# A change to a kernel

A Trainium2 kernel in raw Bass. Each change is traced through the code before it is run; then its result is given, and at the end why.

## The inputs

From the reference program:

~~~python
kernel_name = 'mk_vit_tower_d1_tok_img1024_r4_007efb'
~~~

The reference program's inputs, by name, type and shape:

~~~text
x: float32 [64, 3, 96, 96]
L0_tok_W: float32 [256, 768]
L0_tok_b: float32 [256]
L0_attn_g1: float32 [256]
L0_attn_b1: float32 [256]
L0_attn_Wa: float32 [256, 256]
L0_attn_ba: float32 [256]
L0_attn_Wb: float32 [256, 256]
L0_attn_bb: float32 [256]
L0_attn_Wc: float32 [256, 256]
L0_attn_bc: float32 [256]
L0_attn_g2: float32 [256]
L0_attn_b2: float32 [256]
L0_attn_W1: float32 [256, 1024]
L0_attn_bm1: float32 [1024]
L0_attn_W2: float32 [1024, 256]
L0_attn_bm2: float32 [256]
L0_ffn_w_q: float32 [256, 2048]
L0_ffn_bn_gamma: float32 [2048]
L0_ffn_bn_beta: float32 [2048]
L0_ffn_keys: float32 [8, 64, 2, 128]
L0_ffn_down_embed: float32 [4096, 256]
L0_ffn_up_embed: float32 [4096, 256]
~~~

## The kernel

This version passes the check below. Parts that the changes do not touch are left out, as marked.

~~~python
from contextlib import ExitStack
import numpy as np
import concourse.bass as bass
from concourse import mybir
ALU = mybir.AluOpType
ACT = mybir.ActivationFunctionType
AX_X = mybir.AxisListType.X
F32 = mybir.dt.float32
F16 = mybir.dt.float16
BF16 = mybir.dt.bfloat16
U32 = mybir.dt.uint32
U16 = mybir.dt.uint16
P = 128
IMAGES, SEQ, DIM, PATCH = 64, 36, 256, 768
TOKENS = IMAGES * SEQ
TILES = TOKENS // P
HALVES = 2
BT = 3
BLK = BT * P
BPH = TILES // HALVES // BT
HT = BT * BPH
DC = DIM // P
KC = PATCH // P
HID = 1024
HC = HID // P
HEADS, NKEYS, TOPK = 8, 64, 8
PH = 2 * HEADS
QC = PH * P
PICKS = HEADS * TOPK
EA, EB = 128, 32
GB = 2
GT = GB * P
NBLK = TOKENS // GT
FOLD_AT, SIM_AT, TURN_FIRST, GATE, LAST_SIM = 7, 14, 5, 8, 14
PRE, MID = 10, 13
SHIFT, GROUP = 4, 4
GROUPS = EB // GROUP
RING, RING_MORE = 6, 2
AHEAD = 8
BQ = EB // 2
PAIRS = P // 2
UNIT = 16
X_SCALE = 2.0 ** 11
W_SCALE = 2.0 ** 15
EPS = 1e-5
EXPONENT = 0x7F800000
STEPS = [("Y", 0), ("Y", 1), ("Y", 2), ("tG", 0), ("tG", 1), ("G", 0), ("G", 1), ("tG", 2), ("C", 0), ("G", 2),
         ("tM", 0), ("Ma", 0), ("C", 1), ("Mb", 0), ("C", 2), ("tM", 1), ("Ma", 1), ("tM", 2), ("Mb", 1), ("tF", 0),
         ("T", 0), ("Ma", 2), ("S", 0), ("Mb", 2), ("R", 0), ("tF", 1), ("R", 1), ("tF", 2), ("R", 2)]
INSIDE = {("tG", 0): ("Y", 2, 1), ("C", 1): ("Ma", 0, 4), ("C", 2): ("Mb", 0, 1), ("tM", 1): ("Mb", 0, 2)}
ROW_STEPS = [("Y", 0), ("Y", 1), ("Y", 2), ("G", 0), ("C", 0), ("G", 1), ("G", 2), ("C", 1), ("C", 2),
             ("M", 0), ("M", 1), ("M", 2)]
def numbered(*kinds):
    order = [s for s in STEPS if s[0] in kinds]
    return {s: n for n, s in enumerate(order)}, len(order)
ROW_USE, ROW_USES = numbered("Y", "Mb", "S")
COL_USE, COL_USES = numbered("tG", "tM", "tF", "C")
COLS_USE, COLS_USES = numbered("tG", "tM")
FREE_USE, FREES = numbered("tF", "C")
PART_PRODUCTS = [(w, x, c) for c in range(DC) for w, x in ((0, 0), (0, 1), (1, 0))]
COL_PRODUCTS = [(x, v, c) for x, v in ((0, 0), (0, 1), (1, 0)) for c in range(DC)]
OUT_USE = {}
_n = 0
for _s in STEPS:
    if _s[0] in ("G", "Ma"):
        OUT_USE[_s] = _n
        _n += 3 * DC if _s[0] == "G" else HC
OUT_USES = _n
OB = 3
assert OUT_USES % OB == 0
def vit_tower_kernel(nc, t):
    ctx = ExitStack()
    with ctx:
        def sem(name):
            return ctx.enter_context(nc.semaphore(name))
        def sb(name, shape, dt=F32):
            return ctx.enter_context(nc.sbuf_tensor(name, shape, dt))
        ps = ctx.enter_context(nc.psum_tensor("ps", [P, 8, 512], F32))
        ident = sb("ident", [P, P])
        row_exp = sb("row_exp", [P, PICKS])
        neg_half = sb("neg_half", [P, PH])
        ARENA, FIRST_END, TABLE = 37888, 37376, EB * DC * EA
        arena = sb("arena", [P, FIRST_END + SHIFT * DC * EA + TABLE])
        table_in = arena[:, FIRST_END:FIRST_END + TABLE].rearrange("p (b n) -> p b n", b=EB)
        down_parts = arena[:, FIRST_END + SHIFT * DC * EA:].bitcast(F16) \
            .rearrange("p (b h n) -> p b h n", b=EB, h=2)
        at = [0]
        def carve(*shape, dt=F32):
            n = int(np.prod(shape)) // (1 if dt == F32 else 2)
            v = arena[:, at[0]:at[0] + n]
            at[0] += n
# ... lines 92 to 209 left out
        score = sb("score", [P, HEADS, TOPK])
        pick = sb("pick", [P, HEADS, TOPK], U16)
        places = sb("places", [P, 2, PICKS, 2], U16)
        exps_in = sb("exps_in", [P, PICKS])
        exps = sb("exps", [P, PICKS])
        norm_z = sb("norm_z", [P, HEADS])
        inv_z = sb("inv_z", [P, HEADS])
        keys_xy = sb("keys_xy", [P, 2, PICKS], F16)
        upper = sb("upper", [P, PICKS], F16)
        picks = sb("picks", [P, 2, 3, 2, PICKS])
# ... lines 220 to 227 left out
        def small(*shape):
            n = int(np.prod(shape))
            v = spare_words[:, small_at[0]:small_at[0] + n]
            small_at[0] += n
            assert small_at[0] <= RING_MORE * 512
            return v.rearrange("p (a b) -> p a b", a=shape[0]) if len(shape) == 2 else v
# ... lines 234 to 248 left out
        def ring_slot(i, r, ch):
            return ring[((2 * i + r) * 8 + ch) % RING].rearrange("p (b t) -> p b t", t=16)
        up_store = nc.dram_tensor("up_parts_dram", (P, EB, 2, DIM), F16, kind="Internal").ap()
        def row_slot(j):
            return ps[:, j // 2, (j % 2) * DIM:(j % 2) * DIM + DIM]
        def back_slot(j):
            return ps[:, 2 + j // 2, (j % 2) * DIM:(j % 2) * DIM + DIM]
        def col_slot(c):
            return ps[:, 2 + c, 0:BLK]
        def out_slot(n):
            return ps[:, 4 + n % OB, 0:BLK]
        def weight_slot(m):
            return row_slot(3)[:, 0:P] if m else out_slot(0)[:, 0:P]
# ... lines 262 to 325 left out
        s_sims = sem("sims_in_sbuf")
        s_simsf = sem("sims_in_sbuf_free")
        s_b6 = sem("turn_bank_free")
        s_ones = sem("selector_ready")
        s_d = sem("down_ready")
        s_a = sem("acts_ready")
        s_ex = sem("scores_ready")
        s_em = sem("exponents_ready")
        s_e = sem("exps_ready")
        s_pk = sem("picks_ready")
        s_v = sem("picks_turned")
        s_tv = sem("turned_in_sbuf")
        s_vf = sem("turned_free")
        s_oh = sem("onehots_ready")
        s_g = sem("spread_ready")
        s_gf = sem("spread_multiplied")
        s_hi = sem("product_first_parts_ready")
        s_lo = sem("product_parts_ready")
        s_o = sem("expert_out_ready")
# ... lines 345 to 348 left out
        def _(sp):
# ... lines 350 to 358 left out
            for k in range(BPH):
                sp.wait_ge(s_row, BT * (ROW_USE["Y", k] + 1))
                if k == 0:
                    for j in range(BT):
                        sp.dma_start(patches[:, k, j], t["patches"][BPH, :, j]).then_inc(s_first_patch[j], 16)
                else:
                    sp.dma_start(patches[:, k], t["patches"][BPH + k]).then_inc(s_patch[k], 16)
            def store_rows(hf, k):
                sp.wait_ge(s_xn, hf * BPH + k + 1)
                sp.dma_start(t["resid"][:, (hf * BPH + k) * BT:(hf * BPH + k + 1) * BT, :], embed[:, k]) \
                    .then_inc(s_sp1[k], 16)
                sp.wait_ge(s_colf, hf * FREES + FREE_USE["tF", k] + 2)
                sp.dma_start(t["feat"][:, :, (hf * BPH + k) * BLK:(hf * BPH + k + 1) * BLK], feat[:, k]) \
                    .then_inc(s_sp2[k], 16)
# ... lines 373 to 391 left out
            for k in range(BPH):
                sp.wait_ge(s_sp2[k], 16 * (HALVES + 1))
                sp.wait_ge(s_sp1[k], 16 * (HALVES + 1))
            for r in range(2):
                sp.dma_start(res_row[r], t["resid"][:, r, :]).then_inc(s_res[r], 16)
            def block2(i, par, last):
                for r in range(2):
                    T = 2 * i + r
                    sp.wait_ge(s_of, T + 3)
                    sp.dma_start(t["out"][:, bass.ds(T, 1) if not isinstance(T, int) else slice(T, T + 1), :],
                                 res_row[r].unsqueeze(1)).then_inc(s_st[r], 16)
                    if not last:
                        sp.wait_ge(s_st[r], 16 * i + 16)
                        sp.dma_start(res_row[r].unsqueeze(1),
                                     t["resid"][:, bass.ds(T + 2, 1) if not isinstance(T, int) else slice(T + 2, T + 3), :]) \
                            .then_inc(s_res[r], 16)
            def load2(i, par):
                sp.wait_ge(s_sim, 2 * GB * (i - 1))
                off = i * GT
                sp.dma_start(feat2[:, par], t["feat"][:, :, bass.ds(off, GT) if not isinstance(i, int) else slice(off, off + GT)]) \
                    .then_inc(s_f2[par], 16)
            for i in range(2):
# ... lines 414 to 425 left out
        def _(pool):
            chain = [0]
            def link(ins):
                chain[0] += 1
                ins.then_inc(s_pool, 1)
                pool.wait_ge(s_pool, chain[0])
            link(pool.memset(ident[:, :], 0.0))
            pool.affine_select(out=ident[:, :], in_=ident[:, :], compare_op=ALU.not_equal, fill=1.0,
                               base=0, pattern=[[-1, P]], channel_multiplier=1).then_inc(s_const, 1)
            pool.memset(exps[:, :], 1.0)
            pool.memset(row_exp[:, :], float(np.exp(1.0))).then_inc(s_const, 1)
            pool.memset(neg_half[:, :], -0.5).then_inc(s_const, 1)
            pool.iota(iota8[:, :], pattern=[[1, TOPK]], base=0, channel_multiplier=0,
                      allow_small_or_imprecise_dtypes=True).then_inc(s_const, 1)
            pool.iota(iota_row[:, :], pattern=[[1, EA]], base=0, channel_multiplier=0,
                      allow_small_or_imprecise_dtypes=True).then_inc(s_const, 1)
            pool.wait_ge(s_const, 5)
            def rstd_step(n):
                pool.wait_ge(s_var, n)
                pool.tensor_tensor(rstd[:, :], var_eps[:, :], neg_half[:, 0:BT], ALU.pow).then_inc(s_rstd, 1)
            for hf in range(HALVES):
                nv = [0]
                per_v = 4 * BPH
                def rstd_next():
                    nv[0] += 1
                    rstd_step(hf * per_v + nv[0])
                def centre(k):
                    pool.wait_ge(s_xn, hf * BPH + k + 1)
                    if k == 0:
                        pool.wait_ge(s_rowf, (hf * ROW_USES + ROW_USE["S", 0] + 2) * BT)
                    pool.tensor_tensor(centred[:, k], normed[:, k],
                                       shift.unsqueeze(1).to_broadcast([P, BT, DIM]), ALU.subtract) \
                        .then_inc(s_cen, 1)
                def base(k):
                    pool.wait_ge(s_h2, hf * BPH + BPH)
                    a = resid[:, k]
                    pool.tensor_tensor(a, a, embed[:, k], ALU.add).then_inc(s_pool, 1)
                    pool.wait_ge(s_pool, hf * BPH + k + 1 + chain[0])
                    pool.tensor_tensor(a, a, mlp_bias.unsqueeze(1).to_broadcast([P, BT, DIM]), ALU.add) \
                        .then_inc(s_base, 1)
                for kind, k in ROW_STEPS:
# ... lines 467 to 482 left out
                assert nv[0] == per_v
            for p0, p1, v in ((0, P, 0.0), (0, 1, 1.0), (32, 33, 1.0), (64, 65, 1.0)):
                pool.memset(part_ones[p0:p1, :], v).then_inc(s_ones, 1)
                pool.wait_ge(s_ones, {0: 1, 32: 3, 64: 4}[p0] + (p1 == 1))
            pool.wait_ge(s_fhi, 1)
            pool.tensor_tensor(feat_first[:, 1, :], feat2[:, 0].rearrange("p c n -> p (c n)"),
                               feat_first[:, 0, :], ALU.subtract).then_inc(s_fsplit, 1)
            pool.wait_ge(s_b, 4)
            pool.tensor_tensor(q_scale[:, :], q_vare[:, :], neg_half[:, :], ALU.pow).then_inc(s_bpool, 1)
            def exps_step(T):
                pool.wait_ge(s_ex, T + 1)
                later = score[:, :, 1:TOPK]
                e_in = exps_in[:, :].rearrange("p (h k) -> p h k", h=HEADS)[:, :, 1:TOPK]
                pool.tensor_tensor(e_in, later, score[:, :, 0:1].to_broadcast([P, HEADS, TOPK - 1]),
                                   ALU.subtract).then_inc(s_em, 1)
                pool.wait_ge(s_em, T + 1)
                pool.tensor_tensor(exps[:, :].rearrange("p (h k) -> p h k", h=HEADS)[:, :, 1:TOPK],
                                   row_exp[:, 0:HEADS * (TOPK - 1)].rearrange("p (h k) -> p h k", h=HEADS), e_in,
                                   ALU.pow).then_inc(s_e, 1)
            def split_features(i, parts, par):
                pool.wait_ge(s_fhi, i + 1)
                pool.tensor_tensor(parts[:, 1, :], feat2[:, par].rearrange("p c n -> p (c n)"),
                                   parts[:, 0, :], ALU.subtract).then_inc(s_fsplit, 1)
            def product_rests(i, par, r):
                for ch in range(8):
                    pool.wait_ge(s_hi, (2 * i + r) * 8 + ch + 1)
                    at = r * P + ch % 2 * PAIRS + ch // 2 * UNIT
                    pool.tensor_tensor(act_parts[:, par, :, at:at + 16, 1],
                                       ring_slot(i, r, ch),
                                       act_parts[:, par, :, at:at + 16, 0], ALU.subtract).then_inc(s_lo, 1)
            def block_rests(i, par):
                product_rests(i, par, 0)
                exps_step(2 * i + 2)
                product_rests(i, par, 1)
                if i + 2 < NBLK:
                    split_features(i + 2, feat_parts[par], par)
                exps_step(2 * i + 3)
            split_features(1, feat_parts[1], 1)
            exps_step(0)
            exps_step(1)
            for i in range(NBLK - 1):
                block_rests(i, i % 2)
            product_rests(NBLK - 1, 0, 0)
            product_rests(NBLK - 1, 0, 1)
        @block.scalar
        def _(act):
            act.dma_start(col_par[:, :, :], t["col_par"]).then_inc(s_colpar, 16)
            loads = [("tok_b", tok_bias), ("pos", pos_row), ("mlp_b2", mlp_bias)]
            for name, dst in loads:
                act.dma_start(dst, t[name].to_broadcast([P, DIM])).then_inc(s_bp, 16)
            for name, dst in [("gate_b", gate_bias[:, :, :]),
                              ("mlp_b1", hid_bias[:, :]), ("bn_par", bn_par[:, :, :])]:
# ... lines 535 to 537 left out
            def scale_weights(m, c):
                act.wait_ge(s_wscale, m + 1)
                nc.scalar.activation(raw_w[m][:, c, :], raw_w[m][:, c, :], ACT.Identity,
                                     scale=w_sc[:, m, c:c + 1]).then_inc(s_wwide, 1)
            def first_weights(m, c):
                act.wait_ge(s_wwide, 2 * m + c + 1)
                nc.scalar.activation(part_w[m][:, 0, c, :], raw_w[m][:, c, :], ACT.Copy).then_inc(s_whi, 1)
# ... lines 545 to 548 left out
            for k in range(BPH):
                act.sem_inc(s_sp2[k], 16)
            for hf in range(HALVES):
                for kind, k in STEPS:
                    if kind in ("tG", "tM"):
                        g, n = (0, COLS_USE[kind, k]) if kind == "tG" else (2, COLS_USE[kind, k])
                        act.wait_ge(s_col, hf * COL_USES + COL_USE[kind, k] + 1)
                        if hf * COLS_USES + n:
# ... lines 557 to 564 left out
                    elif kind == "G":
                        if k != 1:
                            act.wait_ge(s_state, hf * BPH + (1 if k == 0 else 2))
                        for n in range(3 * DC):
                            g, e = n // DC, n % DC
# ... lines 570 to 601 left out
            def copy_turned(T):
                act.wait_ge(s_v, T + 1)
                for m in range(2):
                    p0 = m * PAIRS
                    nc.scalar.activation(
                        turned[p0:p0 + PAIRS, :, :, :],
                        ps[p0:p0 + PAIRS, 6, 0:3 * P].rearrange("p (c n) -> p c n", c=3)[:, :, p0:p0 + PAIRS]
                        .unsqueeze(3).to_broadcast([PAIRS, 3, PAIRS, 2]),
                        ACT.Copy).then_inc(s_tv, 1)
                    nc.scalar.activation(turned_w[p0:p0 + PAIRS, :],
                                         ps[p0:p0 + PAIRS, 6, 2 * P + p0:2 * P + p0 + PAIRS],
                                         ACT.Copy).then_inc(s_b6, 1)
            def copy_sims(T, used, first=0, end=2):
                for n in range(first, end):
                    act.wait_ge(s_sim, 2 * T + n + 1)
                    if used and n == 0:
                        act.wait_ge(s_simsf, T - 1)
                    nc.scalar.activation(sims2[T % 2][:, n * 512:(n + 1) * 512], ps[:, 6, :], ACT.Copy) \
                        .then_inc(s_sims, 1)
            def split_features(parts, par, loads):
                act.wait_ge(s_f2[par], loads)
                nc.scalar.activation(parts[:, 0, :], feat2[:, par].rearrange("p c n -> p (c n)"),
                                     ACT.Copy).then_inc(s_fhi, 1)
            def gelus(i, par, first, end):
                for q in range(first, end):
                    act.wait_ge(s_d, 16 * i + q + 1)
                    nc.scalar.activation(acts[:, par, 2 * q:2 * q + 2, :],
                                         ps[:, q % 2, :].rearrange("p (b n) -> p b n", b=2),
                                         ACT.Gelu_apprx_tanh, scale=act_scale[:, 0:1]).then_inc(s_a, 1)
            def product_parts(i, par, r, first, end):
                for ch in range(first, end):
                    act.wait_ge(s_gf, (2 * i + r) * 8 + ch + 1 + 4)
                    at = r * P + ch % 2 * PAIRS + ch // 2 * UNIT
                    nc.scalar.activation(act_parts[:, par, :, at:at + 16, 0],
                                         ring_slot(i, r, ch),
                                         ACT.Copy).then_inc(s_hi, 1)
            act.wait_ge(s_cen, HALVES * BPH)
            act.wait_ge(s_scale, HALVES)
            split_features(feat_first, 0, 16)
            split_features(feat_parts[1], 1, 16)
# ... lines 642 to 645 left out
            for k in range(BPH):
                act.wait_ge(s_sp1[k], 16 * (HALVES + 1))
                act.wait_ge(s_sp2[k], 16 * (HALVES + 1))
            copy_sims(0, False)
            gelus(0, 0, FOLD_AT, SIM_AT)
# ... lines 651 to 656 left out
            def block_of_two(i, par):
                other = 1 - par
                more = i + 1 < NBLK
                product_parts(i, par, 0, 0, 4)
                copy_turned(2 * i + 1)
                product_parts(i, par, 0, 4, 8)
                if i == 0:
                    gelus(1, 1, PRE, MID)
                if more:
                    copy_sims(2 * i + 3, True)
                product_parts(i, par, 1, 0, 4)
                if i and more:
                    gelus(i + 1, other, 0, 1)
                for q, (first, end) in enumerate(((4, 6), (6, 7), (7, 8))):
                    product_parts(i, par, 1, first, end)
                    if i and more:
                        gelus(i + 1, other, q + 1, q + 2)
                if i + 2 < NBLK:
                    split_features(feat_parts[par], par, 16 * (i // 2 + 2))
                if i and more:
                    gelus(i + 1, other, 4, GATE)
                if more:
                    copy_turned(2 * i + 2)
                    gelus(i + 1, other, GATE if i else MID, LAST_SIM)
                if i + 2 < NBLK:
                    copy_sims(2 * i + 4, True, 0, 1)
                if more:
                    gelus(i + 1, other, LAST_SIM, BQ)
                if i + 2 < NBLK:
                    copy_sims(2 * i + 4, True, 1, 2)
# ... lines 687 to 689 left out
        def _(pe):
# ... lines 691 to 698 left out
            for hf in range(HALVES):
                def cols_free(step):
                    order = [x for x in STEPS if x in COL_USE]
                    before = order[order.index(step) - 1]
                    if before in COLS_USE:
                        pe.wait_ge(s_colsb, hf * COLS_USES + COLS_USE[before] + 1)
                    elif step == order[0]:
                        pe.wait_ge(s_colf, hf * FREES + 1)
                    else:
                        pe.wait_ge(s_colf, hf * FREES + FREE_USE[before] + 2)
                def turn(src, kind, k, ready):
                    pe.wait_ge(ready, hf * BPH + k + 1)
                    cols_free((kind, k))
                    for c in range(DC):
                        for j in range(BT):
                            ins = nc.tensor.transpose(col_slot(c)[:, j * P:(j + 1) * P],
                                                      src[:, k, j, c * P:(c + 1) * P], ident[:, :])
                    ins.then_inc(s_col, 1)
                def turn_weight_max(m):
                    pe.wait_ge(s_wmax, m + 1)
                    nc.tensor.matmul(weight_slot(m), w_row_max[:, m:m + 1].to_broadcast([P, P]),
                                     ident[:, :], start=True, stop=True).then_inc(s_wall, 1)
                def rows_free(kind, k, j):
                    pe.wait_ge(s_rowf, (hf * ROW_USES + ROW_USE[kind, k]) * BT + max(j + 1, 2))
                def turn_back(k):
                    pe.wait_ge(s_state, hf * BPH + k + 2)
                    cols_free(("C", k))
                    for j in range(BT):
                        for c in range(DC):
                            ins = nc.tensor.transpose(back_slot(j)[:, c * P:(c + 1) * P],
                                                      state[:, k, c, j * P:(j + 1) * P], ident[:, :])
                    ins.then_inc(s_col, 1)
                def inside(*place):
                    for (kind, k), where in INSIDE.items():
                        if where == place:
                            if kind == "C":
                                turn_back(k)
                            else:
                                turn(normed, kind, k, s_hn if kind == "tG" else s_h2)
                for kind, k in STEPS:
# ... lines 739 to 762 left out
                    elif kind in ("G", "Ma"):
                        pe.wait_ge(s_wlo, 2 if kind == "G" else 4)
                        n_c = COLS_USE["t" + kind[0], k]
                        pe.wait_ge(s_colhi, hf * COLS_USES + n_c + 1)
# ... lines 767 to 813 left out
            def down_piece(i, parts, q, first, end):
                if first == 0:
                    pe.wait_ge(s_a, 16 * i + q + 1)
                for k in range(first, end):
                    b, n = divmod(k, len(PART_PRODUCTS))
                    w, x, c = PART_PRODUCTS[n]
                    ins = nc.tensor.matmul(ps[:, q % 2, b * GT:(b + 1) * GT],
                                           down_parts[:, 2 * q + b, w, c * EA:(c + 1) * EA],
                                           parts[:, x, c * GT:(c + 1) * GT],
                                           start=(n == 0), stop=(n == len(PART_PRODUCTS) - 1))
                if end == 2 * len(PART_PRODUCTS):
                    ins.then_inc(s_d, 1)
            def down(i, parts, first, end):
                for q in range(first, end):
                    down_piece(i, parts, q, 0, 2 * len(PART_PRODUCTS))
            pe.sem_inc(s_a, 2)
            pe.wait_ge(s_rowf, (HALVES * ROW_USES + 1) * BT)
            pe.wait_ge(s_b, 2)
            for c in range(DC):
                ins = nc.tensor.matmul(back_slot(0)[:, c * P:(c + 1) * P], delta[:, c:c + 1].to_broadcast([P, P]),
                                       ident[:, :], start=True, stop=True)
            ins.then_inc(s_bpe, 1)
            pe.wait_ge(s_split, HALVES * GROUPS)
            pe.wait_ge(s_fsplit, 1)
            down(0, feat_first, 0, 2)
# ... lines 839 to 868 left out
            def bank6_free(turns, sim_halves):
                if turns:
                    pe.wait_ge(s_b6, 2 * turns)
                if sim_halves:
                    pe.wait_ge(s_sims, sim_halves)
            def sim_bias_parts(n, first):
                return nc.tensor.matmul(ps[:, 6, :], part_ones[:, :], bias_parts[:, n * 512:(n + 1) * 512],
                                        start=first, stop=not first)
            def sim(i, par, r, n, bias_first=True):
                turns = 2 * i - 1 + r if i else 0
                if r == 0 and n == 0 and i:
                    pe.wait_ge(s_fsplit, i + 1)
# ... lines 881 to 885 left out
                                           w_sim[:, c, n * 512:(n + 1) * 512],
                                           start=(c == 0 and not bias_first),
                                           stop=(c == DC - 1 and bias_first))
                if not bias_first:
                    pe.wait_ge(s_bias, 2)
                    pe.wait_ge(s_ones, 4)
                    ins = sim_bias_parts(n, False)
                ins.then_inc(s_sim, 1)
            def turn_picks(i, r, sim_halves):
                pe.wait_ge(s_pk, 2 * i + r + 1)
                pe.wait_ge(s_vf, 2 * i + r + 1)
                bank6_free(2 * i + r, sim_halves)
                for m in range(3):
                    ins = nc.tensor.transpose(ps[:, 6, m * P:(m + 1) * P],
                                              picks[:, r, m, :, :].rearrange("p a b -> p (a b)"), ident[:, :])
                ins.then_inc(s_v, 1)
            def spread(i, r, u):
                if u % 2 == 0:
                    pe.wait_ge(s_oh, 2 * (2 * i + r) + u // 2 + 1)
# ... lines 905 to 915 left out
            def up(i, par, r, first, end):
                if first == 0:
                    pe.wait_ge(s_lo, (2 * i + r) * 8 + 8 + RING)
                    pe.wait_ge(s_of, 2 * i + r + 2)
                for b in range(first, end):
                    for n, (x, w) in enumerate(((0, 0), (0, 1), (1, 0))):
                        ins = nc.tensor.matmul(ps[:, 7, r * DIM:(r + 1) * DIM],
                                               act_parts[:, par, b, r * P:(r + 1) * P, x],
                                               up_parts[:, b, w, :], start=(b == 0 and n == 0),
                                               stop=(b == EB - 1 and n == 2))
                if end == EB:
                    ins.then_inc(s_o, 1)
# ... lines 928 to 940 left out
            def block_of_two(i, par):
                other = 1 - par
                more = i + 1 < NBLK
                for u in range(4):
                    spread(i, 0, u)
                    if i:
                        up(i - 1, other, 1, 2 * u, 2 * u + 2)
                    if u == 1:
                        turn_picks(i, 1, 4 * i + (6 if more else 4))
                if i:
                    up(i - 1, other, 1, 8, 16)
                else:
                    down(1, feat_parts[1], PRE, MID)
                if more:
                    sim(i + 1, other, 1, 0)
                if i:
                    up(i - 1, other, 1, 16, EB)
                if more:
                    sim(i + 1, other, 1, 1)
                if i == 0:
                    pe.wait_ge(s_up, 16)
                if more:
                    up(i, par, 0, 0, EB)
                for u in range(4):
                    spread(i, 1, u)
                    if not more:
                        up(i, par, 0, u, u + 1)
                    elif i:
                        down_piece(i + 1, feat_parts[other], u // 2, u % 2 * 6, u % 2 * 6 + 6)
                if not more:
                    up(i, par, 0, 4, EB)
                    up(i, par, 1, 0, EB)
                if more:
                    if i:
                        down(i + 1, feat_parts[other], 2, GATE)
                    turn_picks(i + 1, 0, 4 * i + 8)
                    down(i + 1, feat_parts[other], GATE if i else MID, LAST_SIM)
                if i + 2 < NBLK:
                    sim(i + 2, par, 0, 0)
                if more:
                    down(i + 1, feat_parts[other], LAST_SIM, BQ)
                if i + 2 < NBLK:
                    sim(i + 2, par, 0, 1)
# ... lines 984 to 986 left out
        def _(dve):
            V = nc.vector
            V.memset(flat_w[:, :], 0.0).then_inc(s_dve, 1)
            def take_wait():
                return V.memset(spare[:, :], 0.0)
            for k in range(BPH):
                dve.sem_inc(s_sp1[k], 16)
            dve.wait_ge(s_bp, 48)
            V.tensor_tensor(tok_bias, tok_bias, pos_row, ALU.add).then_inc(s_b, 1)
            dve.wait_ge(s_b, 1)
            done = [1]
            def link(ins):
                done[0] += 1
                ins.then_inc(s_dve, 1)
                dve.wait_ge(s_dve, done[0])
# ... lines 1002 to 1012 left out
            V.tensor_tensor(col_sc.rearrange("p (m g) c -> p m g c", g=2), par,
                            col_up.unsqueeze(2).to_broadcast([P, 2, 2, DC]), ALU.mult).then_inc(s_bound, 1)
            def weight_row(m, c):
                return V.tensor_reduce(w_row[:, m, c:c + 1], raw_w[m][:, c, :], AX_X, ALU.max,
                                       apply_absolute_value=True)
            def weight_row_max(m):
                link(V.tensor_tensor(w_row[:, m, :], w_row[:, m, :], col_down[:, m, :], ALU.mult))
                V.scalar_tensor_tensor(out=w_row_max[:, m:m + 1], in0=w_row[:, m, 0:1], scalar=2.0 ** -60,
                                       in1=w_row[:, m, 1:2], op0=ALU.max, op1=ALU.max).then_inc(s_wmax, 1)
            def weight_scale(m):
                dve.wait_ge(s_wall, m + 1)
                one = slice(m, m + 1)
                link(V.tensor_reduce(w_all[:, one], weight_slot(m), AX_X, ALU.max))
                link(V.tensor_scalar(w_pow[:, one].bitcast(U32), w_all[:, one].bitcast(U32), EXPONENT, None,
                                     ALU.bitwise_and))
                link(V.tensor_scalar(w_inv[:, one].bitcast(U32), w_pow[:, one].bitcast(U32), EXPONENT, None,
                                     ALU.bitwise_xor))
                V.tensor_scalar(w_out[:, one], w_pow[:, one], 2.0 ** -14, None, ALU.mult)
                link(V.tensor_scalar(w_up[:, one], w_inv[:, one], 2.0 ** 13, None, ALU.mult))
                V.tensor_scalar(w_sc[:, m, :], col_down[:, m, :], w_up[:, one], None, ALU.mult).then_inc(s_wscale, 1)
# ... lines 1033 to 1037 left out
            def weight_rests(m, c):
                dve.wait_ge(s_whi, 2 * m + c + 1)
                V.tensor_tensor(part_w[m][:, 1, c, :], raw_w[m][:, c, :], part_w[m][:, 0, c, :], ALU.subtract) \
                    .then_inc(s_wlo, 1)
            def mlp_row(c):
                dve.wait_ge(s_mlp1, 16)
                link(weight_row(1, c))
            for hf in range(HALVES):
                n_var = [0]
                def norm(src, dst, ready, meanwhile=None):
# ... lines 1048 to 1053 left out
                    link(ins)
                    V.tensor_scalar(var_eps[:, :], mv[:, :, 1], EPS, None, ALU.add).then_inc(s_var, 1)
                    n_var[0] += 1
                    if meanwhile is not None:
# ... lines 1058 to 1066 left out
                def col_rests(kind, k):
                    n = COLS_USE[kind, k]
                    dve.wait_ge(s_colhi, hf * COLS_USES + n + 1)
                    V.tensor_tensor(cols[:, n % 2, 1, :], col_wide, cols[:, n % 2, 0, :], ALU.subtract) \
                        .then_inc(s_collo, 1)
                def split_table(g):
                    b = EB - GROUP * (g + 1)
                    src = table_in[:, b:b + GROUP, :]
                    link(V.tensor_scalar(down_parts[:, b:b + GROUP, 0, :], src, table_scale[:, 0:1], None, ALU.mult))
                    V.scalar_tensor_tensor(out=down_parts[:, b:b + GROUP, 1, :], in0=src,
                                           scalar=table_scale[:, 0:1], in1=down_parts[:, b:b + GROUP, 0, :],
                                           op0=ALU.mult, op1=ALU.subtract).then_inc(s_split, 1)
                    dve.wait_ge(s_split, hf * GROUPS + g + 1)
                for kind, k in ROW_STEPS:
                    if kind == "Y":
                        for j in range(BT):
                            dve.wait_ge(s_row, (hf * ROW_USES + ROW_USE[kind, k]) * BT + max(j + 1, 2))
                            if j == 0:
                                dve.wait_ge(s_sp1[k], hf * 16 + 16)
                            V.tensor_tensor(embed[:, k, j, :], row_slot(j), tok_bias, ALU.add).then_inc(s_rowf, 1)
                        first = hf == 0 and k == 0
                        if first:
# ... lines 1089 to 1122 left out
                    elif kind == "C":
                        dve.wait_ge(s_col, hf * COL_USES + COL_USE[kind, k] + 1)
                        V.tensor_tensor(resid[:, k, 0:2, :], resid[:, k, 0:2, :],
                                        ps[:, 2, :].rearrange("p (j n) -> p j n", j=2), ALU.add).then_inc(s_dve, 1)
                        done[0] += 1
                        V.tensor_tensor(resid[:, k, 2, :], resid[:, k, 2, :], back_slot(2), ALU.add) \
# ... lines 1129 to 1164 left out
                assert n_var[0] == 4 * BPH
            dve.wait_ge(s_colf, HALVES * FREES + 1)
            link(V.tensor_reduce(mean_c[:, :], sums[:, :, :], AX_X, ALU.add))
            link(V.tensor_scalar(mean_c[:, :], mean_c[:, :], 1.0 / (TOKENS * X_SCALE), None, ALU.mult))
            V.tensor_tensor(delta[:, :], mean_c[:, :], first_col[:, 0, :], ALU.subtract).then_inc(s_b, 1)
            dve.wait_ge(s_b, 2)
            dve.wait_ge(s_bpe, 1)
            dve.wait_ge(s_mom, HALVES * BPH)
            for c in range(DC):
                ins = V.tensor_scalar(outer[:, c, :], back_slot(0), delta[:, c:c + 1], None, ALU.mult)
# ... lines 1175 to 1181 left out
            for h in range(PH):
                dve.wait_ge(s_mom, HALVES * BPH + h + 1)
                if h:
                    dve.wait_ge(s_qvf, h)
# ... lines 1186 to 1188 left out
            dve.wait_ge(s_qvf, PH)
            V.tensor_scalar(q_vare[:, :], q_var[:, :], EPS, None, ALU.add).then_inc(s_b, 1)
            dve.wait_ge(s_const, 5)
            dve.wait_ge(s_bpool, 1)
# ... lines 1193 to 1199 left out
            V.tensor_tensor(sims_odd.rearrange("p (h n) -> p h n", h=PH), keys_t,
                            q_shift[:, :].unsqueeze(2).to_broadcast([P, PH, NKEYS]), ALU.mult).then_inc(s_b, 1)
            link(V.tensor_scalar(out_scale[:, :], powers[:, 0:1], 2.0 ** -17, None, ALU.mult))
            link(V.tensor_tensor(out_scale[:, :], out_scale[:, :], powers[:, 1:2], ALU.mult))
# ... lines 1204 to 1210 left out
            for k in range(BPH):
                dve.wait_ge(s_sp1[k], 16 * (HALVES + 1))
                dve.wait_ge(s_sp2[k], 16 * (HALVES + 1))
            link(take_wait())
            start_chain = done[0]
            def top_keys(T, lk):
                sims = sims2[T % 2]
                dve.wait_ge(s_sims, 2 * T + (1 if T == 0 else 2))
                take_wait()
                for h in range(PH):
                    if T == 0 and h == HEADS:
                        dve.wait_ge(s_sims, 2)
                        V.memset(spare_half[:, :], 0.0)
                    ins = V.max(top_v[:, h, :], sims[:, h * NKEYS:(h + 1) * NKEYS])
                lk(ins)
                V.tensor_tensor(pair_sums.rearrange("p h (a b) -> p h a b", a=TOPK),
                                         top_v[:, 0:HEADS, :].unsqueeze(3).to_broadcast([P, HEADS, TOPK, TOPK]),
                                         top_v[:, HEADS:PH, :].unsqueeze(2).to_broadcast([P, HEADS, TOPK, TOPK]),
                                         ALU.add)
                for h in range(PH):
                    ins = V.max_index(top_i[:, h, :], top_v[:, h, :], sims[:, h * NKEYS:(h + 1) * NKEYS])
                lk(ins)
                V.tensor_scalar(top_f[:, 0:HEADS, :], top_i[:, 0:HEADS, :], 2.0, None, ALU.mult)
                V.tensor_copy(top_f[:, HEADS:PH, :], top_i[:, HEADS:PH, :])
            def top_pairs(par, lk, between=None):
                picked, picked4, picked2 = picked_2[par], picked4_2[par], picked2_2[par]
                for h in range(HEADS):
                    ins = V.max(score[:, h, :], pair_sums[:, h, :])
                lk(ins)
                take_wait().then_inc(s_ex, 1)
                for h in range(HEADS):
                    ins = V.max_index(pick[:, h, :], score[:, h, :], pair_sums[:, h, :])
                if between is not None:
                    final(*between)
                lk(ins)
                flat = pick[:, :, :].rearrange("p h k -> p (h k)").unsqueeze(2).to_broadcast([P, PICKS, 2])
                V.tensor_scalar(places[:, 0], flat, 3, None, ALU.logical_shift_right)
                lk(V.tensor_scalar(places[:, 1], flat, TOPK - 1, None, ALU.bitwise_and))
                n = 2 * PICKS
                lk(V.tensor_tensor(picked.rearrange("p n (i j) -> p n i j", j=2),
                                   iota8[:, :].rearrange("p (i j) -> p i j", j=2).unsqueeze(1)
                                   .to_broadcast([P, n, TOPK // 2, 2]),
                                   places[:, :, :, :].rearrange("p a n j -> p (a n) j").unsqueeze(2)
                                   .to_broadcast([P, n, TOPK // 2, 2]), ALU.is_equal))
                by_head = picked.rearrange("p (h k) j -> p h k j", h=PH)
                lk(V.tensor_tensor(by_head, by_head,
                                   top_f[:, :, :].unsqueeze(2).to_broadcast([P, PH, TOPK, TOPK]), ALU.mult))
                lk(V.tensor_tensor(picked4, picked[:, :, 0:4], picked[:, :, 4:8], ALU.add))
                lk(V.tensor_tensor(picked2, picked4[:, :, 0:2], picked4[:, :, 2:4], ALU.add))
                lk(V.tensor_tensor(keys_xy[:, :, :].rearrange("p a n -> p (a n)"), picked2[:, :, 0],
                                   picked2[:, :, 1], ALU.add))
            def experts(r, lk):
                twice_x, key_y = keys_xy[:, 0, :], keys_xy[:, 1, :]
                lk(V.tensor_scalar(upper[:, :], key_y, float(EB), None, ALU.is_ge))
                V.tensor_tensor(picks[:, r, 0, :, :], twice_x.unsqueeze(1).to_broadcast([P, 2, PICKS]),
                                upper[:, :].unsqueeze(1).to_broadcast([P, 2, PICKS]), ALU.add) \
                    .then_inc(s_simsf, 1)
                V.scalar_tensor_tensor(out=picks[:, r, 1, :, :],
                                       in0=upper[:, :].unsqueeze(1).to_broadcast([P, 2, PICKS]), scalar=-float(EB),
                                       in1=key_y.unsqueeze(1).to_broadcast([P, 2, PICKS]),
                                       op0=ALU.mult, op1=ALU.add)
            def weights(T, r, lk):
                dve.wait_ge(s_e, T + 1)
                e3 = exps[:, :].rearrange("p (h k) -> p h k", h=HEADS)
                lk(V.tensor_reduce(norm_z[:, :], e3, AX_X, ALU.add))
                lk(V.reciprocal(inv_z[:, :], norm_z[:, :]))
                for m in range(2):
                    ins = V.scalar_tensor_tensor(out=picks[:, r, 2, m, :].rearrange("p (h k) -> p h k", h=HEADS),
                                                 in0=e3, scalar=W_SCALE,
                                                 in1=inv_z[:, :].unsqueeze(2).to_broadcast([P, HEADS, TOPK]),
                                                 op0=ALU.mult, op1=ALU.mult)
                ins.then_inc(s_pk, 1)
            def hots(T, lk):
                dve.wait_ge(s_tv, 2 * T + 2)
                dve.wait_ge(s_b6, 2 * T + 2)
                V.tensor_tensor(wt_lo[:, :, :], turned_w.unsqueeze(2).to_broadcast([P, PAIRS, 2]),
                                wt_hi, ALU.subtract).then_inc(s_vf, 1)
                def pairwise(v):
                    return v.rearrange("p t (n j) -> p t n j", j=2)
                def of_pick(v, n):
                    return v.unsqueeze(2).to_broadcast([P, PAIRS, n // 2, 2])
                def places_row(n):
                    return iota_row[:, 0:n].rearrange("p (n j) -> p n j", j=2).unsqueeze(1) \
                        .to_broadcast([P, PAIRS, n // 2, 2])
                b_hi, b_lo = pairwise(hot_b_hi), pairwise(hot_b_lo)
                lk(V.tensor_tensor(b_lo, places_row(EB), of_pick(at_b, EB), ALU.is_equal))
                V.tensor_tensor(pairwise(hot_a), places_row(EA), of_pick(at_a, EA), ALU.is_equal)
                wt_2, wt_2lo = of_pick(wt_hi, EB), of_pick(wt_lo[:, :, :], EB)
                for p0 in range(0, PAIRS, PAIRS // 2):
                    half = slice(p0, p0 + PAIRS // 2)
                    lk(V.tensor_tensor(b_hi[:, half], b_lo[:, half], wt_2[:, half], ALU.mult))
                    V.tensor_tensor(b_lo[:, half], b_lo[:, half], wt_2lo[:, half], ALU.mult).then_inc(s_oh, 1)
            def products(i, par, r):
                dve.wait_ge(s_a, 16 * i + 16 + 2)
                for ch in range(PAIRS // 8):
                    dve.wait_ge(s_g, (2 * i + r) * 8 + ch + 1)
                    dve.wait_ge(s_lo, (2 * i + r) * 8 + ch + 1)
                    at = r * P + ch % 2 * PAIRS + ch // 2 * UNIT
                    V.scalar_tensor_tensor(out=ring_slot(i, r, ch),
                                           in0=acts[:, par, :, at:at + 16], scalar=prod_scale[:, 0:1],
                                           in1=ps[:, 2 + ch % 4, :].rearrange("p (t b) -> p b t", b=EB),
                                           op0=ALU.mult, op1=ALU.mult).then_inc(s_gf, 1)
            def final(i, r):
                T = 2 * i + r
                dve.wait_ge(s_o, T + 1)
                dve.wait_ge(s_res[r], 16 * i + 16)
                V.scalar_tensor_tensor(out=res_row[r], in0=ps[:, 7, r * DIM:(r + 1) * DIM],
                                       scalar=out_scale[:, 0:1], in1=res_row[r], op0=ALU.mult,
                                       op1=ALU.add).then_inc(s_of, 1)
            def linker(first):
                n = [0]
                def lk(ins):
                    n[0] += 1
                    ins.then_inc(s_dve, 1)
                    dve.wait_ge(s_dve, first + n[0])
                return lk, n
            lk, n = linker(start_chain)
            def block_of_two(i, par):
                T = 2 * i
                more = i + 1 < NBLK
                products(i, par, 0)
                if more:
                    top_keys(T + 2, lk)
                    top_pairs(0, lk, (i - 1, 1) if i else None)
                    experts(0, lk)
                hots(T + 1, lk)
                if not more:
                    final(i - 1, 1)
                products(i, par, 1)
                if more:
                    top_keys(T + 3, lk)
                    weights(T + 2, 0, lk)
                    top_pairs(1, lk)
                    experts(1, lk)
                final(i, 0)
                if more:
                    hots(T + 2, lk)
                    weights(T + 3, 1, lk)
            top_keys(0, lk)
            top_pairs(0, lk)
            experts(0, lk)
            top_keys(1, lk)
            weights(0, 0, lk)
            top_pairs(1, lk)
            experts(1, lk)
            hots(0, lk)
            weights(1, 1, lk)
            for i in range(NBLK):
                block_of_two(i, i % 2)
            final(NBLK - 1, 1)
def kernel(x, L0_tok_W, L0_tok_b, L0_attn_g1, L0_attn_b1, L0_attn_Wa, L0_attn_ba, L0_attn_Wb, L0_attn_bb,
           L0_attn_Wc, L0_attn_bc, L0_attn_g2, L0_attn_b2, L0_attn_W1, L0_attn_bm1, L0_attn_W2, L0_attn_bm2,
           L0_ffn_w_q, L0_ffn_bn_gamma, L0_ffn_bn_beta, L0_ffn_keys, L0_ffn_down_embed, L0_ffn_up_embed):
    import concourse.bacc as bacc
    from concourse.bass_utils import run_bass_kernel_spmd
    def rows(w):
        w = np.asarray(w)
        return w.reshape(-1, P, w.shape[1]).transpose(1, 0, 2)
    def columns(v):
        return np.asarray(v).reshape(-1, P).T
# ... lines 1371 to 1399 left out
    t = {k[3:]: nc.dram_tensor(k, v.shape, mybir.dt.from_np(v.dtype), kind="ExternalInput").ap()
         for k, v in arrays.items()}
    t["resid"] = nc.dram_tensor("resid_dram", (P, TILES, DIM), F32, kind="Internal").ap()
    t["feat"] = nc.dram_tensor("feat_dram", (P, DC, TOKENS), F32, kind="Internal").ap()
    out = nc.dram_tensor("out", (TOKENS, DIM), F32, kind="ExternalOutput").ap()
# ... lines 1405 to 1409 left out
~~~

## The check

Each version is built for the chip and then run in the instruction-level simulator with its race detector on. The run must end, and the outputs must be finite and agree with the reference within bounds. A version can fail by a data race, a semaphore race, a deadlock, NaN or inf, wrong values, a read of memory that it has not written, or a refusal by the build. The simulator fills memory that was never written with NaN and refuses most reads of bytes that still belong to an earlier tile. The race detector takes semaphore waits and drains, with what follows from them, as order. Queue order serves between TensorE's matmuls and transposes, except in the row-tile case below; on another engine it does not order a compute instruction's write after an earlier compute instruction's read, whatever the distance. It also counts as data races, when nothing orders them, two engines on one PSUM bank and 32-partition quadrant, reads included; two matmuls from different row tiles of one tiling mode into one bank and quadrant; and two Pool instructions in which different Q7 cores both read or both write the same 16 partitions, the cores being counted from each operand's start partition. A wait on an engine's compute instruction covers its earlier compute instructions. Most reads of SBUF or PSUM bytes last written under another tensor's name are refused, padding included.

## Change 1, to the kernel above

~~~diff
--- before.py
+++ after.py
@@ -78,6 +78,7 @@
         ps = ctx.enter_context(nc.psum_tensor("ps", [P, 8, 512], F32))
         ident = sb("ident", [P, P])
         row_exp = sb("row_exp", [P, PICKS])
+        neg_one = sb("neg_one", [P, HEADS])
         neg_half = sb("neg_half", [P, PH])
         ARENA, FIRST_END, TABLE = 37888, 37376, EB * DC * EA
         arena = sb("arena", [P, FIRST_END + SHIFT * DC * EA + TABLE])
@@ -332,7 +333,8 @@
         s_ex = sem("scores_ready")
         s_em = sem("exponents_ready")
         s_e = sem("exps_ready")
-        s_pk = sem("picks_ready")
+        s_ab = sem("pick_places_ready")
+        s_pk = sem("pick_weights_ready")
         s_v = sem("picks_turned")
         s_tv = sem("turned_in_sbuf")
         s_vf = sem("turned_free")
@@ -434,6 +436,7 @@
                                base=0, pattern=[[-1, P]], channel_multiplier=1).then_inc(s_const, 1)
             pool.memset(exps[:, :], 1.0)
             pool.memset(row_exp[:, :], float(np.exp(1.0))).then_inc(s_const, 1)
+            pool.memset(neg_one[:, :], -1.0)
             pool.memset(neg_half[:, :], -0.5).then_inc(s_const, 1)
             pool.iota(iota8[:, :], pattern=[[1, TOPK]], base=0, channel_multiplier=0,
                       allow_small_or_imprecise_dtypes=True).then_inc(s_const, 1)
@@ -489,6 +492,7 @@
                                feat_first[:, 0, :], ALU.subtract).then_inc(s_fsplit, 1)
             pool.wait_ge(s_b, 4)
             pool.tensor_tensor(q_scale[:, :], q_vare[:, :], neg_half[:, :], ALU.pow).then_inc(s_bpool, 1)
+            chain[0] += HALVES * BPH
             def exps_step(T):
                 pool.wait_ge(s_ex, T + 1)
                 later = score[:, :, 1:TOPK]
@@ -499,6 +503,22 @@
                 pool.tensor_tensor(exps[:, :].rearrange("p (h k) -> p h k", h=HEADS)[:, :, 1:TOPK],
                                    row_exp[:, 0:HEADS * (TOPK - 1)].rearrange("p (h k) -> p h k", h=HEADS), e_in,
                                    ALU.pow).then_inc(s_e, 1)
+            def weights(T, r):
+                e3 = exps[:, :].rearrange("p (h k) -> p h k", h=HEADS)
+                pool.wait_ge(s_e, T + 1)
+                if T > 1:
+                    pool.wait_ge(s_v, T - 1)
+                by_4 = exps_in[:, 0:HEADS * 4].rearrange("p (h k) -> p h k", h=HEADS)
+                by_2 = exps_in[:, HEADS * 4:HEADS * 6].rearrange("p (h k) -> p h k", h=HEADS)
+                link(pool.tensor_tensor(by_4, e3[:, :, 0:4], e3[:, :, 4:8], ALU.add))
+                link(pool.tensor_tensor(by_2, by_4[:, :, 0:2], by_4[:, :, 2:4], ALU.add))
+                link(pool.tensor_tensor(norm_z[:, :], by_2[:, :, 0], by_2[:, :, 1], ALU.add))
+                link(pool.tensor_scalar(norm_z[:, :], norm_z[:, :], 1.0 / W_SCALE, None, ALU.mult))
+                link(pool.tensor_tensor(inv_z[:, :], norm_z[:, :], neg_one[:, :], ALU.pow))
+                pool.tensor_tensor(picks[:, r, 2, :, :].rearrange("p m (h k) -> p m h k", h=HEADS),
+                                   e3.unsqueeze(1).to_broadcast([P, 2, HEADS, TOPK]),
+                                   inv_z[:, :].unsqueeze(1).unsqueeze(3).to_broadcast([P, 2, HEADS, TOPK]),
+                                   ALU.mult).then_inc(s_pk, 1)
             def split_features(i, parts, par):
                 pool.wait_ge(s_fhi, i + 1)
                 pool.tensor_tensor(parts[:, 1, :], feat2[:, par].rearrange("p c n -> p (c n)"),
@@ -513,13 +533,16 @@
             def block_rests(i, par):
                 product_rests(i, par, 0)
                 exps_step(2 * i + 2)
+                weights(2 * i + 2, 0)
                 product_rests(i, par, 1)
                 if i + 2 < NBLK:
                     split_features(i + 2, feat_parts[par], par)
                 exps_step(2 * i + 3)
+                weights(2 * i + 3, 1)
             split_features(1, feat_parts[1], 1)
-            exps_step(0)
-            exps_step(1)
+            for T in range(2):
+                exps_step(T)
+                weights(T, T)
             for i in range(NBLK - 1):
                 block_rests(i, i % 2)
             product_rests(NBLK - 1, 0, 0)
@@ -892,6 +915,7 @@
                     ins = sim_bias_parts(n, False)
                 ins.then_inc(s_sim, 1)
             def turn_picks(i, r, sim_halves):
+                pe.wait_ge(s_ab, 2 * i + r + 1)
                 pe.wait_ge(s_pk, 2 * i + r + 1)
                 pe.wait_ge(s_vf, 2 * i + r + 1)
                 bank6_free(2 * i + r, sim_halves)
@@ -1268,18 +1292,7 @@
                 V.scalar_tensor_tensor(out=picks[:, r, 1, :, :],
                                        in0=upper[:, :].unsqueeze(1).to_broadcast([P, 2, PICKS]), scalar=-float(EB),
                                        in1=key_y.unsqueeze(1).to_broadcast([P, 2, PICKS]),
-                                       op0=ALU.mult, op1=ALU.add)
-            def weights(T, r, lk):
-                dve.wait_ge(s_e, T + 1)
-                e3 = exps[:, :].rearrange("p (h k) -> p h k", h=HEADS)
-                lk(V.tensor_reduce(norm_z[:, :], e3, AX_X, ALU.add))
-                lk(V.reciprocal(inv_z[:, :], norm_z[:, :]))
-                for m in range(2):
-                    ins = V.scalar_tensor_tensor(out=picks[:, r, 2, m, :].rearrange("p (h k) -> p h k", h=HEADS),
-                                                 in0=e3, scalar=W_SCALE,
-                                                 in1=inv_z[:, :].unsqueeze(2).to_broadcast([P, HEADS, TOPK]),
-                                                 op0=ALU.mult, op1=ALU.mult)
-                ins.then_inc(s_pk, 1)
+                                       op0=ALU.mult, op1=ALU.add).then_inc(s_ab, 1)
             def hots(T, lk):
                 dve.wait_ge(s_tv, 2 * T + 2)
                 dve.wait_ge(s_b6, 2 * T + 2)
@@ -1339,22 +1352,18 @@
                 products(i, par, 1)
                 if more:
                     top_keys(T + 3, lk)
-                    weights(T + 2, 0, lk)
                     top_pairs(1, lk)
                     experts(1, lk)
                 final(i, 0)
                 if more:
                     hots(T + 2, lk)
-                    weights(T + 3, 1, lk)
             top_keys(0, lk)
             top_pairs(0, lk)
             experts(0, lk)
             top_keys(1, lk)
-            weights(0, 0, lk)
             top_pairs(1, lk)
             experts(1, lk)
             hots(0, lk)
-            weights(1, 1, lk)
             for i in range(NBLK):
                 block_of_two(i, i % 2)
             final(NBLK - 1, 1)
~~~

### Trace

1. Diff, hunk by hunk.
 - New SBUF tensor `neg_one` [128, 8] F32, 32 bytes per partition.
 - Semaphore `s_ab` added; `s_pk` only renamed in its label.
 - Pool `memset(neg_one, -1.0)`, without an increment, before the `neg_half` memset.
 - `chain[0] += HALVES * BPH` on Pool, for `s_pool`.
 - New Pool `weights(T, r)`: reads `exps`, writes `exps_in`, `norm_z`, `inv_z`, `picks[:, r, 2]`; waits `s_e`, `s_v`, `s_pool`; increments `s_pk`.
 - `block_rests` and the Pool prologue call it after each `exps_step`.
 - PE `turn_picks` also waits `s_ab`.
 - DVE `weights` is deleted; the last instruction of `experts` increments `s_ab`.
 - Four DVE calls of `weights` are deleted.

2. Is `neg_one` written before it is read? Its memset precedes the `neg_half` memset, which increments `s_const`, and Pool has `pool.wait_ge(s_const, 5)`. A wait on an engine's compute instruction covers its earlier compute instructions, so the write is ordered before the first `pow`. The five increments are affine_select, `row_exp`, `neg_half`, `iota8` and `iota_row`; the count stays 5. The space growth is small.

3. Does the `s_pool` count match? TILES = 2304/128 = 18 and BPH = 18/2/3 = 3. The first `link` gives 1. `base(k)` adds one `s_pool` per k per half: 6 in all, waited as `hf * BPH + k + 1 + chain[0]` with chain 1, that is 2 to 7. After the addition chain is 7, so the first `link` in `weights` waits for 8, met only when all earlier increments and that instruction are complete. The addition stands after both halves, so `base` still sees 1. Any `link` in the left-out Pool lines would move chain and `s_pool` together.

4. Data flow of Pool `weights(0, 0)`. `pool.wait_ge(s_e, 1)` covers the `pow` that read `e_in` and wrote `exps`, so overwriting `exps_in` with `by_4` (columns 0:32) is safe. `by_2` is 32:48; both are wholly written before reading. The chain 8→4→2→1 sums eight values per head; column 0 of each head in `exps` is 1.0 from the memset. `norm_z` is scaled by 1/W_SCALE, then raised to -1: W_SCALE/z. The product equals the old `e * W_SCALE / z`. Shapes: output [128, 2, 8, 8], both inputs broadcast to that; everything is SBUF, so Pool's ban on PSUM is respected. Each dependent pair has a `link`, which satisfies the Trainium skill's GPSIMD warning that consecutive Pool instructions are no barrier.

5. Could the next `exps_step` overwrite `exps` while the final multiply reads it? The multiply has no Pool wait behind it. The next `exps_step(1)` issues the subtract into `exps_in`, then `pool.wait_ge(s_em, 2)`, and only then the `pow` writing `exps`. That wait is on an instruction after the multiply, so it covers it. The subtract itself writes `exps_in`, last read by the `norm_z` add, which `link` waited for. `inv_z` is rewritten only behind further links.

6. `picks[:, r, 2]` against PE. For T = 2, r = 0, `s_v >= 1` means the turn of tile 0 has read slot 0. For T = 3, `s_v >= 2` covers tile 1; for T = 34 it asks 33, tile 32. T = 0 and 1 have no earlier reader. `turn_picks` waits `s_ab` for DVE's two planes (`experts`' last instruction covers the earlier ones) and `s_pk` for Pool's.

7. Does a wait cycle arise? Middle trip i = 5: Pool runs `product_rests(5, 0)`, `exps_step(12)`, `weights(12, 0)`. It needs `s_ex` 13 from `top_pairs` in DVE block 5, before `products(5, 1)`, and `s_v >= 11`, tile 10's turn, made at the end of block 4. `weights(13, 1)` needs `s_v >= 12`, tile 11's turn, after `u == 1` early in block 5. Nothing there waits on the Pool work that follows. No cycle is seen.

8. The removed block carried `dve.wait_ge(s_e, T + 1)`. What did it order beyond `exps`? Pool's `exps_step(T)` reads `score[:, :, 1:TOPK]` and `score[:, :, 0:1]`. DVE's `top_pairs` for T + 1 writes `V.max(score[:, h, :], pair_sums[:, h, :])` in the same single-buffered tensor. That is a cross-engine write after read, and each DVE `weights` call stood between or near such pairs. Steady state and prologue need separate tracing.

9. Steady state, i = 0 and general. `top_pairs(T + 2)` comes after `products(i, par, 0)`, whose ch = 7 waits `s_lo >= 16i + 8`. From `up`'s `+ 8 + RING`, `s_lo` carries a preset of 6, so this demands Pool's `product_rests(i, ..., 0)` to have completed two chunks. These are issued after `exps_step(2i + 1)`, so that read of `score` is covered. `top_pairs(T + 3)` follows `products(i, par, 1)`, whose ch = 7 needs `s_lo >= 16i + 16`, two chunks of r = 1, after `exps_step(2i + 2)`. Last trip i = 17 has no `top_pairs`. The loop stays ordered without the removed wait.

10. Prologue. New DVE order: `top_keys(0)`, `top_pairs(0)`, `experts(0)`, `top_keys(1)`, `top_pairs(1)`. `top_pairs(0)` raises `s_ex` to 1; Pool then reads `score` in `exps_step(0)`. DVE meets only one outside wait before rewriting `score`: `dve.wait_ge(s_sims, 4)` in `top_keys(1)`. The `lk` waits are on DVE's own `s_dve`. `s_sims` comes from Act's `copy_sims`, fed by PE's `sim`.

11. Could the `s_sims` path imply that Pool's read is done? The calls for tile 1 are left out on both engines. However, in the earlier version `top_keys(1)` had to finish before DVE `weights(0, 0)` raised `s_pk` to 1, so tile 1's sims cannot depend on `s_pk` or on the turn of tile 0, or that version would have stopped. Pool's signals before the read, such as `s_fsplit` 2 from `split_features(1, ...)`, precede `exps_step(0)` and prove nothing about it. The signals after the read and before `s_ex` 2 were `s_em` 1 and `s_e` 1; their only printed waiters are Pool itself and, formerly, the deleted DVE line. `turns = ... if i else 0` also shows that `sim` of block 0 asks for no turn.

12. So the Pool subtract of `exps_step(0)` and DVE's first `V.max` into `score` in `top_pairs(1)` have no order. In time the Pool read may well finish first, since `experts(0)` and sixteen `V.max` plus sixteen `max_index` lie between, but a race detector that follows semaphores does not count distance.

13. Weighing. The new Pool arithmetic, counts and turn waits close. The lost `s_e` wait leaves one write after read on `score` between tiles 0 and 1, present on every schedule for a detector of order. Values would probably be right, so the forecast is a data race on `score` between Pool's read and DVE's write in the prologue; the remaining doubt is a left-out wait on `s_e` or `s_em`.

Verdict before the run: it fails with a data race (chance of passing: 7 in 100).

### Result

The version failed with a data race.

~~~text
RaceCondition: Single-core race (core 0)
WRITE(score) without proper synchronization with prior op READ(score) which is Pool instruction #63, but this WRITE is only synchronized with Pool instructions through #61.
Prior Instruction I-316 :  PL TensorTensor wait:S[scores_ready]>=1 out=[dt.float32@exps_in_set+1:[[64, 128], [8, 8], [1, 7]]] in=[dt.float32@score_set+1:[[64, 128], [8, 8], [1, 7]], dt.float32@score_set:[[64, 128], [8, 8], [0, 7]]] op=AluOpType.subtract  update:S[exponents_ready]++1
Current Instruction I-12943 : DVE Max out=[dt.float32@score_set:[[64, 128], [1, 8]]] in=[dt.float32@arena_set+36608:[[46592, 128], [1, 64]]] 
~~~

## Trying a fix

Step 12 found this fault: Pool instruction #63, waiting `scores_ready` >= 1, is tile 0's subtract; DVE `Max` is ordered only through Pool #61. A repair needs a DVE wait between `top_keys(1, lk)` and `top_pairs(1, lk)`; step 9's loop pairs need none.

~~~diff
--- before.py
+++ after.py
@@ -1362,4 +1362,5 @@
             experts(0, lk)
             top_keys(1, lk)
+            dve.wait_ge(s_e, 1)
             top_pairs(1, lk)
             experts(1, lk)
~~~

Count 1 of `s_e` comes from tile 0's `pow`, issued after the subtract that reads `score` and behind its `s_em` wait, so DVE's rewrite is ordered. The old DVE call waited at this same point, and Pool needs only `s_ex` 1 from DVE there, so no cycle appears. The second `s_e` increment follows Pool's own wait for the first. The remaining risk is a fault of the moved arithmetic or left-out overlays that the early stop hid. Chance of passing: 86 in 100.

The patched version passed the check.

The run confirms that one DVE wait on `s_e` orders tile 0's read of `score` before tile 1's rewrite; the patched version was not run on a chip. It cures the fault. The wait on `s_e` also covers tile 0's `pow`, which a wait on `s_em` would not. That "step 9's loop pairs need none" rests on the left-out `s_lo` preset; the pass agrees.

## Why change 1 failed

The deciding rule comes from the check: between different engines only semaphore waits, drains and what follows from them count as order. Before the change, the wait at the head of the deleted `weights(0, 0, lk)` protected `score` between the first two tiles.

On a chip the missing order is a real hazard, since the Trainium skill's big-picture page says engines run independently and unsynced access is hazardous. Wrong values are not shown: much DVE work lies between, and a chip was not run.

The trace in hindsight. Step 8 asked what else the deleted wait ordered, and steps 10 to 12 reached the reported pair.

Step 6 is false: "for T = 34 it asks 33, tile 32". NBLK = 2304 / 256 = 9, so the last T is 17, asking `s_v` >= 16, tile 15. Step 9 is false: "Last trip i = 17"; it is 8. Step 11 is false of the changed version, though true of the earlier kernel: "The signals after the read and before `s_ex` 2 were `s_em` 1 and `s_e` 1"; five `s_pool` links (8 to 12) and `s_pk` 1 also come there. `s_pk` first returns to DVE through `hots(0, lk)`, after the racing write, so the finding stands.

Steps 9 and 11 rested on left-out lines: the `s_lo` preset and tile 1's sims. The failing run settles step 13's doubt about a hidden wait. The patched version adds order only in the prologue and passed, which agrees with step 9 on the loop.

To carry over. When work moves from one engine to another, list each wait deleted with it and check which other buffers it protected, here the reuse of `score` after Pool's read. Trace the prologue apart from the loop, since the loop's other waits may not exist there.
